# A change to a kernel

A Trainium2 kernel in raw Bass. Each change is traced through the code before it is run; then its result is given, and at the end why.

## The inputs

The reference program's inputs, by name, type and shape:

~~~text
x: float32 [625, 1024]
src: int32 [20000]
dst: int32 [20000]
edge_type_2: int32 [20000]
edge_type_8: int32 [20000]
L0_gnn_ln_weight: float32 [1024]
L0_gnn_W_rel: float32 [2, 1024, 286]
L0_gnn_W_root: float32 [1024, 286]
L0_gnn_conv_bias: float32 [286]
L0_gnn_wo_weight: float32 [286, 1024]
L1_gnn_weight: float32 [8, 1024, 1024]
L1_gnn_root: float32 [1024, 1024]
L1_gnn_bias: float32 [1024]
L1_gnn_w_gate: float32 [2048, 1024]
L1_gnn_b_gate: float32 [1024]
~~~

## The kernel

This version passes the check below. Parts that the changes do not touch are left out, as marked.

~~~python
import math
from contextlib import ExitStack
import concourse.bass as bass
from concourse import mybir
ALU = mybir.AluOpType
ACT = mybir.ActivationFunctionType
AX = mybir.AxisListType
F32 = mybir.dt.float32
F16 = mybir.dt.float16
I32 = mybir.dt.int32
RMAX = bass.bass_isa.ReduceOp.max
P = 128
NODES, D = 625, 1024
NT = -(-NODES // P)
NPAD = NT * P
TAIL = NODES - (NT - 1) * P
EVEN = TAIL // 16 * 16
DC = D // P
HALF = D // 2
F = 286
FC = -(-F // P)
FPAD = FC * P
R0, R1 = 2, 8
EDGES = 20000
RUN = 160
EP = EDGES // RUN
# ... lines 27 to 32 stand in the diff
NWIN = NPAD // PAIR
PCOLS = PAIR * REL_ALL
MCOLS = NT * PCOLS
BANK_WINS = 5
BANK_NODES = BANK_WINS * PAIR
BANK_COLS = NT * BANK_NODES * REL_ALL
BANKS = NPAD // BANK_NODES
BATCH = 2 * BANK_WINS
# ... lines 41 to 47 stand in the diff
EXP_MASK = 0x7F800000
EXP_ONE = 1 << 23
EXP_LEAST = 27
X_GAIN = 2.0 ** 9
PROD_GAIN = 2.0 ** -17
X1_GAIN = 2.0 ** 8
PROD1_GAIN = 2.0 ** -16
EPS_RMS, EPS_LN = 1e-6, 1e-5
U_W0, U_WO, U_ROOT, U_REL = 0, 1, 2, 4
F3 = (1 + R0) * F
# ... lines 58 to 62 left out
KB = DC // 2
# ... lines 64 to 73 left out
def build(nc, x_d, src_d, dst_d, t2_d, t8_d, lnw_d, wrel_d, wroot_d, cb_d, wo_d,
          w1_d, root_d, b1_d, wg_d, bg_d, out_d):
    with ExitStack() as ctx:
# ... lines 77 to 80 left out
        def sem(name):
            return ctx.enter_context(nc.semaphore(name))
# ... lines 83 to 85 left out
        xT = sb("xT", [P, 2, DC, NPAD], F16)
        stage = sb("stage", [P, 2, DC * HALF], F32)
        wsplit = sb("wsplit", [P, RING_W, 2, KB * FB], F16)
        key_mem = sb("key_mem", [P, HALF], F32)
        p_mem = sb("p_mem", [P, 2 * NT * HALF], F32)
        vec = sb("vec", [P, D], F32)
        convb = sb("convb", [P, F], F32)
        ident = sb("ident", [P, P], F32)
        iota_lo = sb("iota_lo", [P, P], F16)
        win_key = sb("win_key", [P, MCOLS], F16)
        win_row = sb("win_row", [P, NWIN], F16)
        neg_row = sb("neg_row", [1, P], F16)
        firsts = sb("firsts", [EP, KT + 1], F32)
        tops = sb("tops", [EP, KT], I32)
        ones = sb("ones", [P, 1], F16)
        eps = sb("eps", [P, 4], F32)
        flag = sb("flag", [1, 1], I32)
        spare = sb("spare", [P, 1], F32)
        rcnt0 = sb("rcnt0", [P, R0, NT], F32)
        rcnt = sb("rcnt", [P, R1, NT], F32)
        sc = sb("sc", [P, 4, 4], I32)
        rows = sb("rows", [P, 2, 4, NT], I32)
# ... lines 108 to 110 left out
        lnw = sb("lnw", [DC, P], F32)
        lnwT = sb("lnwT", [P, DC], F32)
        w0_scale = sb("w0_scale", [P, DC], F32)
        am0 = sb("am0", [P, DC], F32)
        ar0 = sb("ar0", [P, DC], F32)
# ... lines 116 to 121 left out
        coef0 = sb("coef0", [P, R0, NT], F32)
# ... lines 123 to 131 left out
        w_cnt = R0 * NT * NPAD // 2
        cnt = cu_mem[:, 0:w_c8 + w_cnt].bitcast(F16).rearrange("p (r s n) -> p r s n", r=REL_ALL, s=NT)
        cnt8, cnt2 = cnt[:, 0:R1, :, :], cnt[:, R1:REL_ALL, :, :]
        acc0 = u_mem[:, w_cnt:w_cnt + NT * FPAD].rearrange("p (t f) -> p t f", t=NT)
        us = c_mem[:, 0:2 * NT * D].bitcast(F32).rearrange("p (t d) -> p t d", t=NT)
        uT = c_mem[:, 2 * NT * D:4 * NT * D].rearrange("p (a c n) -> p a c n", a=2, c=DC)
        def p_f16(at, parts, *shape):
            n = math.prod(shape)
            v = p_mem[0:parts, at:at + n // 2].bitcast(F16)
            names = "abc"[:len(shape)]
            return v.rearrange(f"p ({' '.join(names)}) -> p {' '.join(names)}", **dict(zip(names, shape)))
        lo_at, key_at = 0, BATCH * P
        spread_at = key_at + BATCH * MCOLS
        any_at = spread_at + NWIN * REL_ALL // 2
        base_at = any_at + BANK_COLS // 2
        kf_at = ANY_RING * ANY * (P + BANK_COLS) // 2
        oh_lo = p_f16(lo_at, P, 2, BATCH, P)
        oh_key = p_f16(key_at, P, 2, BATCH, MCOLS)
# ... lines 150 to 156 stand in the diff
        any_key = p_f16(any_at, P, BANK_COLS)
        any_base = p_mem[:, base_at:base_at + BANKS]
        any_f = p_mem[0:EP, kf_at:kf_at + 3 * RUN].rearrange("p (e a) -> p e a", a=3)
        ring_lo = p_f16(0, EP, ANY_RING, ANY, P)
        ring_key = p_f16(ANY_RING * ANY * P // 2, EP, ANY_RING, ANY, BANK_COLS)
        fields = key_mem[0:EP, :].bitcast(F16).rearrange("p (a e) -> p a e", a=4)
        LOW, DST64, KEY8, KEY2 = range(4)
        st_mem = stage[:, :, :].rearrange("p s w -> p (s w)")
        w_q = NT * R0 * F // 2
        q_part = [st_mem[:, a * w_q:(a + 1) * w_q].bitcast(F16).rearrange("p (s f) -> p s f", s=NT) for a in range(2)]
        root_stage = xT[:, :, :, :].rearrange("p a c n -> p (a c n)")[:, 0:2 * DC * HALF].bitcast(F32)
        w0_land = u_mem[:, w_cnt:w_cnt + DC // 2 * F3 // 2].bitcast(F16).rearrange("p (c f) -> p c f", c=DC // 2)
        wo_at = 2 * DC * HALF - FC * D
# ... lines 170 to 172 left out
        yT = p_mem[:, 0:FC * NPAD].bitcast(F16).rearrange("p (a c n) -> p a c n", a=2, c=FC)
        elu_tmp = p_mem[:, FC * NPAD:FC * NPAD + NT * F].rearrange("p (t f) -> p t f", t=NT)
        p_land = p_mem[:, 4 * KB * FB:4 * KB * FB + KB * FB // 2].bitcast(F16)
# ... lines 176 to 180 left out
        s_tot = [p_mem[:, n * w_s:(n + 1) * w_s].rearrange("p (c n) -> p c n", c=KB) for n in range(4)]
# ... lines 182 to 184 left out
        p_part = [[p_mem[:, s * w_p + a * w_p // 2:s * w_p + (a + 1) * w_p // 2].bitcast(F16).rearrange(
            "p (t f) -> p t f", t=NT) for a in range(2)] for s in range(2)]
        zx = [p_mem[:, s * w_p:(s + 1) * w_p].rearrange("p (t f) -> p t f", t=NT) for s in range(2)]
        e_at = DC * F3
        edges = st_mem[0:EP, e_at:e_at + 4 * SPAN].bitcast(I32).rearrange("p (a e) -> p a e", a=4)
        edges_end = st_mem[96:EP, e_at:e_at + 4 * SPAN].bitcast(I32).rearrange("p (a e) -> p a e", a=4)
        DST, SRC, TYPE8, TYPE2 = range(4)
        lo_at16 = 2 * DC * F3
        lo_spread = sp_mem[:, lo_at16:lo_at16 + NWIN * SUB].rearrange("p (j b) -> p j b", b=SUB)
        sc_f, rows_f = sc[:, :, :].bitcast(F32), rows[:, :, :, :].bitcast(F32)
        psP = ps("psP", [P, NT, 512], F32)
        psA = ps("psA", [P, 2, 512], F32)
        psC = ps("psC", [P, 512], F32)
# ... lines 198 to 200 left out
        nodes_loaded = sem("nodes_loaded")
        types_loaded = sem("types_loaded")
        lnw_loaded = sem("lnw_loaded")
        lnwT_ready = sem("lnwT_ready")
# ... lines 205 to 209 left out
        consts_ready = sem("consts_ready")
        pool_steps = sem("pool_steps")
        pool_turns = sem("pool_turns")
        dve_steps = sem("dve_steps")
        seed_ready = sem("seed_ready")
        ones_ready = sem("ones_ready")
        starts_ready = sem("starts_ready")
        fields_ready = sem("fields_ready")
# ... lines 218 to 224 stand in the diff
        onehot_ready = sem("onehot_ready")
        win_counted = sem("win_counted")
        win_copied = sem("win_copied")
        any_keys = sem("any_keys")
        any_ready = sem("any_ready")
        any_used = sem("any_used")
        any_copied = sem("any_copied")
        lnw_turned = sem("lnw_turned")
# ... lines 233 to 309 left out
        def unit_weights(i):
            st, hi, lo = flat_weights(i)
            c = FC if i == U_WO else DC
            return [v.rearrange("p (c f) -> p c f", c=c) for v in (st, hi, lo)]
        def flat_weights(i):
            if i == U_W0:
                n = DC * F3
# ... lines 317 to 321 left out
        def raw_block(i, slot, k, f):
            v = stage_of(i, slot).rearrange("p (c f) -> p c f", c=DC)
# ... lines 324 to 331 left out
                return t_block(0)
            if n == T2:
                return t_block(1)
            return raw_block(i, slot, *{B11: (0, 0), B12: (0, 1), B21: (1, 0), B22: (1, 1), T4: (1, 0)}[n])
        TDIFF = {T1: 1, T2: 2, T4: 3, T3: 4}
        def scale_col(i, slot):
# ... lines 338 to 345 stand in the diff
                    for b in range(2):
                        batch(2 * it + (k0 + b), (k0 + b) % 2)
                k0 = k1 - (k1 - k0) % 2
            for k in range(k0, k1):
                batch(k, k % 2)
        GATE = [(0, 0), (1, 0), (0, 1), (1, 1)] + [(t, h) for t in range(2, NT) for h in range(2)]
        def gate_turn(n):
            t, h = GATE[n]
            return 2 * t + h
        REL = U_REL
# ... lines 356 to 367 stand in the diff
            for t in range(2):
                sp.dma_start(x[:, t, :], x_d[t * P:(t + 1) * P, :]).then_inc(x_loaded[t], 16)
            sp.dma_start(lnw[:, :], lnw_d.rearrange("(c p) -> c p", p=P)).then_inc(lnw_loaded, 16)
            for t in range(2, NT - 1):
                sp.dma_start(x[:, t, :], x_d[t * P:(t + 1) * P, :]).then_inc(x_loaded[t], 16)
            sp.wait_ge(x_padded, 1)
# ... lines 374 to 379 left out
            for a in range(2):
                part = slice(a * DC // 2, (a + 1) * DC // 2)
# ... lines 382 to 385 left out
            def load(i, slot, src):
                if not (isinstance(i, int) and i - 2 < U_REL):
                    sp.wait_ge(wlo_ready, weight_blocks(i - 1))
                sp.dma_start(stage[:, slot, :].rearrange("p (c f) -> p c f", c=DC), src).then_inc(stage_full[slot], 16)
            sp.wait_ge(w0_lo, DC)
# ... lines 391 to 395 left out
            sp.dma_start(stage_of(U_ROOT, 0).rearrange("p (c f) -> p c f", c=DC),
# ... lines 397 to 399 left out
            sp.wait_ge(agg0_full, NT * R0)
            w1_v = w1_d.rearrange("r (c p) f -> p (r c) f", p=P)
            sp.wait_ge(wsum_ready, 5)
            load(U_REL, 0, w1_v[:, 0:DC, 0:HALF])
# ... lines 404 to 407 left out
            load(U_REL + 1, 1, w1_v[:, 0:DC, HALF:D])
            with sp.Fori(1, R1) as r:
                for h in range(2):
                    load(U_REL + 2 * r + h, h, w1_v[:, bass.ts(r, DC), h * HALF:(h + 1) * HALF])
# ... lines 412 to 429 left out
        def _(pool):
            nc.gpsimd.memset(ident[:, :], 0.0).then_inc(pool_steps, 1)
            pool.wait_ge(pool_steps, 1)
            nc.gpsimd.affine_select(out=ident[:, :], in_=ident[:, :], compare_op=ALU.not_equal, fill=1.0, base=0,
                                    pattern=[[-1, P]], channel_multiplier=1).then_inc(consts_ready, 1)
            loose = dict(channel_multiplier=0, allow_small_or_imprecise_dtypes=True)
            def window_keys(out, nodes, n_types, types):
                v = out.rearrange("p (h n r) -> p h n r", h=NT, n=nodes)
                nc.gpsimd.iota(v[:, :, :, types], pattern=[[8, NT], [64, nodes], [1, n_types]],
                               base=0, **loose).then_inc(consts_ready, 1)
            nc.gpsimd.iota(iota_lo[:, :], pattern=[[1, P]], base=0, **loose).then_inc(consts_ready, 1)
            window_keys(win_key[:, :], PAIR, R1, slice(0, R1))
            window_keys(win_key[:, :], PAIR, R0, slice(R1, REL_ALL))
            window_keys(any_key, BANK_NODES, R1, slice(0, R1))
            window_keys(any_key, BANK_NODES, R0, slice(R1, REL_ALL))
            nc.gpsimd.iota(any_base, pattern=[[64 * BANK_NODES, BANKS]], base=0, **loose).then_inc(consts_ready, 1)
            pool.wait_ge(seed_ready, 4)
            nc.gpsimd.partition_all_reduce(spare[:, :], eps[:, 3:4], P, RMAX).then_inc(consts_ready, 1)
# ... lines 448 to 451 left out
            pool.wait_ge(w0_sums, DC // 2 + 1)
            pool.sem_inc(pool_turns, 1)
            nc.gpsimd.partition_all_reduce(ar0[:, :], am0[:, :], P, RMAX).then_inc(max_ready, 1)
            pool.wait_ge(w0_lo, DC)
            nc.gpsimd.memset(unit_weights(U_WO)[0][:, FC - 1, :], 0.0).then_inc(wo_padded, 1)
            unit_max(U_WO, 1, 1)
            with pool.Fori(1, UNITS // 2) as k:
# ... lines 459 to 461 left out
        def _(act):
            load_edges(act, ((TYPE8, t8_d), (TYPE2, t2_d)), types_loaded)
            act.wait_ge(seed_ready, 4)
            nc.scalar.activation(std[:, 0, 0:1], eps[:, 3:4], ACT.Sqrt, bias=eps[:, 0:1])
            def square_x(t):
                act.wait_ge(x_loaded[t], 16 if t < NT - 1 else 32)
                nc.scalar.activation(xs[:, t, :], x[:, t, :], ACT.Square, accum_out=ss[:, t:t + 1]).then_inc(sumsq_ready, 1)
# ... lines 469 to 480 stand in the diff
                for g in range(2):
                    n = 2 * NT * k + 2 * t + g
                    act.wait_ge(turned, n + 1)
                    nc.scalar.activation(dst[:, 0, 4 * g:4 * g + 4, t * P:(t + 1) * P],
                                         psA[:, g, :].rearrange("p (c n) -> p c n", c=4),
                                         ACT.Copy, scale=gain).then_inc(turned_hi, 1)
# ... lines 487 to 489 left out
            def wo_high():
# ... lines 491 to 493 left out
                nc.scalar.activation(hi, st, ACT.Copy, scale=sc_f[:, scale_col(U_WO, 1), 2:3]).then_inc(wo_hi, 1)
            def weight_sum(i, slot, loads):
                act.wait_ge(stage_full[slot], loads)
                st = stage_of(i, slot)
                for n in range(4):
                    part = slice(n * KB * FB, (n + 1) * KB * FB)
# ... lines 500 to 510 left out
            def raw_high(i, slot):
                act.wait_ge(scale_step, 4 * i + 4)
                for n, (k, f) in enumerate(RAW):
# ... lines 514 to 516 left out
                    nc.scalar.activation(split_block(b % RING_W, 0), raw_block(i, slot, k, f), ACT.Copy,
                                         scale=sc_f[:, scale_col(i, slot), 2:3]).then_inc(whi_ready, 1)
            def step_high(j, slot, n, first=False):
# ... lines 520 to 525 left out
                nc.scalar.activation(split_block(n, 0), step_block(REL, slot, n), ACT.Copy,
                                     scale=sc_f[:, scale_col(REL, slot), 2:3]).then_inc(whi_ready, 1)
            def copy_bank(m, bank, copied):
                src = psP[:, bank, 0:BANK_COLS].rearrange("p (s n r) -> p r s n", s=NT, n=BANK_NODES)
                nc.scalar.activation(cnt[:, :, :, bass.ts(m, BANK_NODES)], src, ACT.Copy).then_inc(copied, 1)
# ... lines 531 to 534 left out
            def copy_batches(k0, k1):
                by_twos(act, k0, k1, copy_batch)
            def copy_any():
                with act.Fori(0, BANKS // 2) as it:
                    for b in range(2):
                        act.wait_ge(any_used, (2 * it + (b + 1)) * (RUN // ANY) + ANY_RING)
                        copy_bank(2 * it + b, b, any_copied)
            def q_high(t, h):
                act.wait_ge(q_full, 2 * t + h + 1)
                src, cols = ((psA[:, 0, F:FH], slice(0, FH - F)), (psA[:, 1, 0:FH], slice(FH - F, F3 - F)))[h]
                nc.scalar.activation(q_part[0][:, t, cols], src, ACT.Copy, scale=PROD_GAIN).then_inc(q_hi, 1)
            st0, hi0, _ = unit_weights(U_W0)
            def w0_sums_first():
                act.wait_ge(lnwT_ready, 1)
                act.wait_ge(w0_loaded[0], 48)
                for c in range(DC // 2):
                    nc.scalar.activation(w0_land[:, c, :], st0[:, c, :], ACT.Abs, scale=lnwT[:, c:c + 1],
                                         accum_out=am0[:, c:c + 1]).then_inc(w0_sums, 1)
# ... lines 553 to 583 stand in the diff
                        copy_batch(k, b)
                    if n % 2:
                        q_high(t, n // 2)
            copy_tile(0)
            with act.Fori(1, NT - 1) as t:
# ... lines 589 to 594 stand in the diff
            wo_high()
            def elu_exponential(t):
                act.wait_ge(agg0_done, R0 * t + R0)
                nc.scalar.activation(elu_tmp[:, t, :], acc0[:, t, 0:F], ACT.Exp, bias=eps[:, 2:3]).then_inc(elu_exp, 1)
            def y_high(t):
                act.wait_ge(y_turned, t + 1)
                nc.scalar.activation(yT[:, 0, :, t * P:(t + 1) * P],
                                     psA[:, t % 2, 0:FPAD].rearrange("p (c n) -> p c n", c=FC), ACT.Copy).then_inc(y_hi, 1)
# ... lines 603 to 631 left out
            for n, ready in ((0, 1), (1, 3), (2, 4)):
                act.wait_ge(stot_ready, ready)
                nc.scalar.activation(s_mem[:, n, 0, :, :], s_tot[n], ACT.Copy).then_inc(s_hi, 1)
# ... lines 635 to 640 left out
            nc.scalar.activation(xT[:, 0, 0:KB, 2 * P:4 * P], s_tot[3], ACT.Copy).then_inc(s_hi, 1)
# ... lines 642 to 644 left out
            def bank(n):
                return psP[:, n, :].rearrange("p (t f) -> p t f", t=2)
            def rel_step(j, slot, loads, settled=True, ahead=True):
                hi = p_part[slot][0]
                def high(dst, src, gain=1.0):
                    nc.scalar.activation(dst, src, ACT.Copy, scale=gain).then_inc(p_hi, 1)
                act.wait_ge(prod, STEPS * j + 1)
                nc.scalar.activation(p1_tmp, bank(0), ACT.Copy, scale=PROD1_GAIN).then_inc(p1_ready, 1)
# ... lines 653 to 658 left out
                high(hi[:, 0:2, 0:FB], bank(0), PROD1_GAIN)
# ... lines 660 to 668 left out
                high(hi[:, 4, :], psP[:, 4, :], PROD1_GAIN)
# ... lines 670 to 677 left out
            with act.Fori(0, R1 - 2) as k:
# ... lines 679 to 681 left out
            def gate_first(h):
# ... lines 683 to 689 left out
                nc.scalar.activation(zx[h][:, 2:4, 0:FB], bank(0), ACT.Copy,
# ... lines 691 to 698 left out
            for t in range(NT):
                nc.scalar.activation(us[:, t, :], u[:, t, :], ACT.Copy, scale=rows_f[:, 1, 2, t:t + 1]).then_inc(us_ready, 1)
# ... lines 701 to 721 left out
        def _(pe):
            pe.wait_ge(consts_ready, 1)
            pe.wait_ge(starts_ready, 1)
            def gather(out, *parts):
                terms = [(fields[:, a, k * STEP:k * STEP + P], starts[:, k, :]) for a in parts for k in range(KT)]
# ... lines 727 to 732 left out
            gather(psC[:, 0:NWIN], LOW).then_inc(low_gathered, 1)
            pe.wait_ge(fields_ready, 3)
            gather(psP[:, 4, 0:NWIN], DST64, KEY8).then_inc(keys_gathered, 1)
            pe.wait_ge(fields_ready, 4)
            gather(psP[:, 3, 0:NWIN], DST64, KEY2).then_inc(keys_gathered, 1)
            def turn(k, t, src, ready):
                pe.wait_ge(ready, t + 1)
                for g in range(2):
# ... lines 741 to 743 left out
                    for c in range(4):
                        last = nc.tensor.transpose(psA[:, g, c * P:(c + 1) * P],
                                                   src[:, t, (4 * g + c) * P:(4 * g + c + 1) * P], ident[:, :])
                    last.then_inc(turned, 1)
            def count_batch(k, b):
                pe.wait_ge(onehot_ready, k + 1)
                for i in range(2):
                    pe.wait_ge(win_copied, 2 * k + (i + 1))
                    out = psP[:, 2 * b + i, 0:BANK_COLS].rearrange("p (s n r) -> p s (n r)", s=NT, n=BANK_NODES)
# ... lines 753 to 758 left out
            def count_batches(k0, k1):
                by_twos(pe, k0, k1, count_batch)
            def count_any():
                def quad(bank, q, first):
                    pe.wait_ge(any_ready, q + 1)
                    slot = q % ANY_RING
                    for e in range(ANY):
                        last = nc.tensor.matmul(psP[:, bank, 0:BANK_COLS], ring_lo[:, slot, e, :], ring_key[:, slot, e, :],
                                                start=(first and e == 0), stop=False, skip_group_check=True)
                    last.then_inc(any_used, 1)
                with pe.Fori(0, BANKS // 2) as it:
                    for b in range(2):
                        q0 = (2 * it + b) * (RUN // ANY)
                        pe.wait_ge(any_copied, 2 * it + (b + 1))
                        quad(b, q0, True)
                        with pe.Fori(1, RUN // ANY) as p:
                            quad(b, q0 + p, False)
            def product(out, lhs, i, t, cols, part=None):
                _, hi, lo = unit_weights(i)
                chunks = FC if i == U_WO else DC
                for c in part or range(chunks):
                    for a, w, first in ((0, hi, c == 0), (0, lo, False), (1, hi, False)):
                        last = nc.tensor.matmul(out, lhs[:, a, c, bass.ts(t, P)], w[:, c, cols],
                                                start=first, stop=(c == chunks - 1 and a == 1))
                return last
            def raw_product(out, lhs, i, t):
                s0 = weight_blocks(i) % RING_W
                out = out.rearrange("p (k f) -> p k f", k=2)
                for c in range(DC):
                    s, cols = s0 + 2 * (c // KB), slice(c % KB * FB, (c % KB + 1) * FB)
                    for a, b, first in ((0, 0, c == 0), (0, 1, False), (1, 0, False)):
                        last = nc.tensor.matmul(out, lhs[:, a, c, bass.ts(t, P)], wsplit[:, s:s + 2, b, cols],
                                                start=first, stop=(c == DC - 1 and a == 1))
# ... lines 792 to 795 left out
            def count_tile(t, count_first=True):
                for n in range(4):
                    h, a = n // 2, n % 2
                    if count_first:
                        for k, b in block_batches(t, n):
                            count_batch(k, b)
                    if a == 0:
                        pe.wait_ge(q_done, 3 * t + (2 + h))
                    pe.wait_ge(w0_lo, (a + 1) * DC // 2)
                    pe.wait_ge(turned_split, 2 * NT)
                    last = product(psA[:, h, 0:FH], xT, U_W0, t, slice(h * FH, (h + 1) * FH),
                                   range(a * DC // 2, (a + 1) * DC // 2))
                    if a:
                        last.then_inc(q_full, 1)
# ... lines 810 to 834 stand in the diff
                    for s in range(NT):
                        last = nc.tensor.matmul(degrees[:, r, t:t + 1], counts[:, s, t * P:(t + 1) * P], ones[:, :],
                                                start=(s == 0), stop=(s == NT - 1))
                return last
            def degrees8(r0, r1):
                for r in range(r0, r1):
                    degree(r, cnt8[:, r, :, :]).then_inc(deg_full, 1)
            pe.wait_ge(win_copied, BANKS + 4)
            with pe.If(wrong_order >= 1):
                count_any()
                pe.wait_ge(any_copied, BANKS + 2)
            pe.wait_ge(lnwT_ready, 1)
            for r in range(R0):
# ... lines 848 to 852 left out
            def aggregate0(t):
                for r in range(R0):
                    n = R0 * t + r
                    if n >= 3:
                        pe.wait_ge(agg0_done, n - 2)
                    for s in range(NT):
                        for a in range(2):
                            last = nc.tensor.matmul(psP[:, 2 + n % 3, 0:F], cnt2[:, r, s, t * P:(t + 1) * P],
# ... lines 861 to 863 left out
            def turn_y(t):
# ... lines 865 to 867 left out
                for c in range(FC):
                    last = nc.tensor.transpose(psA[:, t % 2, c * P:(c + 1) * P], acc0[:, t, c * P:(c + 1) * P], ident[:, :])
                last.then_inc(y_turned, 1)
            def wo_product(t):
# ... lines 872 to 874 left out
                else:
                    pe.wait_ge(agg0_done, NT * R0)
                pe.wait_ge(y_hi, t + 1)
                pe.wait_ge(y_lo, t + 1)
                for n in range(2 * t, 2 * t + 2):
                    if n >= NT:
                        pe.wait_ge(wo_added, n - NT + 1)
                    product(psP[:, n % NT, :], yT, U_WO, t, slice(n % 2 * HALF, (n % 2 + 1) * HALF)).then_inc(wo_full, 1)
            def root_product(t):
# ... lines 884 to 887 left out
                raw_product(psP[:, t, :], xT, U_ROOT, t).then_inc(root_full, 1)
# ... lines 889 to 917 left out
            def seven(j, turns=()):
                first = isinstance(j, int) and j == 0
                gate = isinstance(j, int) and j == 2 * R1 + 1
                def part(n, bank, col, lhs, first, done=False):
                    for tt in range(len(lhs)):
                        for c in range(KB):
                            for a, b in ((0, 0), (0, 1), (1, 0)):
                                last = nc.tensor.matmul(psP[:, bank, (col + tt) * FB:(col + tt + 1) * FB], lhs[tt](a, c),
# ... lines 926 to 934 left out
                Z, X, Y, W, V = range(NT)
# ... lines 936 to 954 left out
                part(T2, X, 0, s_tiles(S2), True).then_inc(prod, 1)
# ... lines 956 to 969 left out
                part(T3, X, 0, s_tiles(S3), False).then_inc(prod, 1)
# ... lines 971 to 995 left out
            for t in range(NT):
                pe.wait_ge(root_done, t + 1)
                raw_product(psP[:, t, :], xT, U_ROOT + 1, t).then_inc(root_full, 1)
# ... lines 999 to 1004 left out
            with pe.Fori(0, R1 - 2) as k:
# ... lines 1006 to 1019 left out
            def gate_product(n):
# ... lines 1021 to 1027 left out
                raw_product(psP[:, n % NT, :], uT, U_GU + h, t).then_inc(z_full, 1)
# ... lines 1029 to 1040 left out
        def _(dve):
# ... lines 1042 to 1061 left out
            for cols, v in ((slice(RUN, RUN + 48), PAD_LOW), (slice(RUN + 48, SPAN), PAD_HIGH)):
                nc.vector.memset(edges_end[:, :, cols], v).then_inc(edges_padded, 1)
            for n, v in enumerate((EPS_RMS, EPS_LN, -1.0, EPS_LN / 4)):
                nc.vector.memset(eps[:, n:n + 1], v).then_inc(seed_ready, 1)
            nc.vector.memset(row_tmp, 1.0).then_inc(ones_ready, 1)
            nc.vector.memset(neg_row[:, :], -64.0).then_inc(ones_ready, 1)
            nc.vector.memset(ones[:, :], 1.0).then_inc(ones_ready, 1)
            dve.wait_ge(ones_ready, 3)
# ... lines 1070 to 1076 stand in the diff
            for k in range(KT + 1):
                last = ts(below[:, k, :], win_row[0:EP, :], firsts[:, k:k + 1], None, ALU.is_gt)
            step(last)
            tt(starts, below[:, 0:KT, :], below[:, 1:KT + 1, :], ALU.subtract).then_inc(starts_ready, 1)
# ... lines 1081 to 1087 stand in the diff
                dve.wait_ge(low_gathered, 1)
                nc.vector.tensor_copy(lo_spread[:, j0:j1, :],
                                      psC[:, j0:j1].unsqueeze(2).broadcast_to([P, j1 - j0, SUB])).then_inc(low_spread, 1)
                dve.wait_ge(low_spread, n)
            def norm_x(t):
                dve.wait_ge(rms_std_ready, t + 1)
                step(nc.vector.reciprocal(rstd[:, 0, t:t + 1], std[:, 0, t:t + 1]))
                ts(xs[:, t, :], x[:, t, :], rstd[:, 0, t:t + 1], None, ALU.mult).then_inc(xs_ready, 1)
            def order_checks():
                step(ts(tops[:, :], dst[:, STEP:RUN + 1:STEP], 1, None, ALU.bitwise_or))
                tt(wrong[:, 0:RUN], dst[:, 0:RUN], dst[:, 1:RUN + 1], ALU.is_gt).then_inc(wrong_ready, 1)
                tt(wrong[:, RUN:RUN + KT], tops[:, :], dst[:, P - 1:SPAN:STEP], ALU.is_ge).then_inc(wrong_ready, 1)
# ... lines 1100 to 1107 left out
            def unit_scale(i, slot, shape_of=None):
# ... lines 1109 to 1113 left out
                else:
                    nc.vector.tensor_reduce(asum[:, slot:slot + 1], ar[:, slot, :], AX.X, ALU.add).then_inc(asum_ready, 1)
                    dve.wait_ge(asum_ready, i - 1)
                    top = asum[:, slot:slot + 1]
                for k, f in enumerate(exponents([sc[:, c, a:a + 1] for a in range(4)], top.bitcast(I32))):
# ... lines 1119 to 1155 left out
            low_table = iota_lo[:, :].rearrange("p (a b) -> p a b", b=SUB).unsqueeze(1).broadcast_to([P, BATCH, P // SUB, SUB])
            key_table = win_key[:, :].rearrange("p (a r) -> p a r", r=REL_ALL).unsqueeze(1).broadcast_to(
                [P, BATCH, NT * PAIR, REL_ALL])
            def onehot_batch(k, b):
                dve.wait_ge(win_counted, 2 * k + 2)
                low = lo_spread[:, bass.ts(k, BATCH), :].unsqueeze(2).broadcast_to([P, BATCH, P // SUB, SUB])
                key = key_spread[:, bass.ts(k, BATCH), :].unsqueeze(2).broadcast_to([P, BATCH, NT * PAIR, REL_ALL])
                tt(oh_lo[:, b, :, :].rearrange("p j (a b) -> p j a b", b=SUB), low_table, low, ALU.is_equal)
                tt(oh_key[:, b, :, :].rearrange("p j (a r) -> p j a r", r=REL_ALL), key_table, key,
                   ALU.is_equal).then_inc(onehot_ready, 1)
            def onehot_batches(k0, k1):
                by_twos(dve, k0, k1, onehot_batch)
            def onehot_any():
                e = slice(0, RUN)
# ... lines 1170 to 1173 left out
                table = any_key[0:EP, :].rearrange("p (a r) -> p a r", r=REL_ALL)
                with dve.Fori(0, BANKS) as g:
                    base = any_base[0:EP, bass.ts(g, 1)]
                    with dve.Fori(0, RUN // ANY) as p:
                        q = g * (RUN // ANY) + p
                        dve.wait_ge(any_used, q + 1)
                        slot = q % ANY_RING
                        for n in range(ANY):
                            i = (ANY * p).with_bounds(min_val=0, max_val=RUN - ANY) + n
                            ts(ring_lo[:, slot, n, :], iota_lo[0:EP, :], any_f[:, i, 0:1], None, ALU.is_equal)
                            key = ring_key[:, slot, n, :].rearrange("p (a r) -> p a r", r=REL_ALL)
                            for a, types in ((1, slice(0, R1)), (2, slice(R1, REL_ALL))):
                                last = ts(key[:, :, types], table[:, :, types], base, any_f[:, i, a:a + 1],
                                          ALU.add, ALU.is_equal)
                        last.then_inc(any_ready, 1)
            def first_sums(t, h):
                dve.wait_ge(q_hi, 2 * t + (h + 1))
                if h == 0:
                    stt(acc0[:, t, 0:F], psA[:, 0, 0:F], ci[:, 0:1], convb[:, :], ALU.mult, ALU.add).then_inc(q_done, 1)
                src, cols = ((psA[:, 0, F:FH], slice(0, FH - F)), (psA[:, 1, 0:FH], slice(FH - F, F3 - F)))[h]
                stt(q_part[1][:, t, cols], src, PROD_GAIN, q_part[0][:, t, cols], ALU.mult, ALU.subtract).then_inc(q_done, 1)
            st0, hi0, lo0 = unit_weights(U_W0)
# ... lines 1196 to 1235 stand in the diff
            unit_scale(U_W0, 0)
            dve.wait_ge(scale_step, 3)
            ts(w0_scale[:, :], lnwT[:, :], sc_f[:, U_W0, 2:3], None, ALU.mult).then_inc(w0_scaled, 1)
            nc.vector.memset(acc0[:, :, F:FPAD], 0.0).then_inc(acc_padded, 1)
            dve.wait_ge(scale_step, 4)
            step(ts(ci[:, 0:1], sc_f[:, U_W0, 3:4], 1.0 / X_GAIN, None, ALU.mult))
            step(ts(ci[:, 1:2], ci[:, 0:1], 1.0 / PROD_GAIN, None, ALU.mult))
# ... lines 1243 to 1259 stand in the diff
                        for k, b in block_batches(t, n):
                            onehot_batch(k, b)
                    if n == 0 and not first:
                        first_sums(t - 1, 1)
# ... lines 1264 to 1271 stand in the diff
            unit_scale(U_WO, 1)
            dve.wait_ge(deg0_full, 1)
            rc0 = rcnt0[:, :, :].rearrange("p r t -> p (r t)")
            step(ts(rc0, psC[:, R1 * NT:(R1 + R0) * NT], 1.0, None, ALU.max))
            step(nc.vector.reciprocal(rc0, rc0))
            step(ts(coef0[:, :, :].rearrange("p r t -> p (r t)"), rc0, ci[:, 1:2], None, ALU.mult))
            dve.wait_ge(acc_padded, 1)
            dve.wait_ge(q_done, 3 * NT + 3)
            def agg0_add(t):
                for r in range(R0):
                    n = R0 * t + r
# ... lines 1283 to 1285 left out
                    stt(acc0[:, t, 0:F], psP[:, 2 + n % 3, 0:F], coef0[:, r, t:t + 1], acc0[:, t, 0:F],
                        ALU.mult, ALU.add).then_inc(agg0_done, 1)
            def elu_end(t0, t1):
# ... lines 1289 to 1292 left out
                step(nc.vector.tensor_reduce(rowmax[:, 0, t0:t1], acc0[:, t0:t1, 0:F], AX.X, ALU.max))
                row_scales([rows[:, 0, a, t0:t1] for a in range(4)], rowmax[:, 0, t0:t1].bitcast(I32), least=127)
# ... lines 1295 to 1326 left out
            for t in range(NT):
                for h in range(2):
# ... lines 1329 to 1332 left out
                    stt(xv, psP[:, n % NT, :], cy[:, t:t + 1], xv, ALU.mult, ALU.add).then_inc(wo_added, 1)
# ... lines 1334 to 1349 left out
            def root_out(h, t):
                k = NT * h + t + 1
                dve.wait_ge(root_full, k)
                stt(u[:, t, h * HALF:(h + 1) * HALF], psP[:, t, :], ci[:, 3:4], vec[:, h * HALF:(h + 1) * HALF],
# ... lines 1354 to 1380 left out
            def bank(n):
                return psP[:, n, :].rearrange("p (t f) -> p t f", t=2)
            def rel_step(j, slot, agg=None, ahead=True):
                hi, lo = p_part[slot]
                left, right, low_rows, high_rows = slice(0, FB), slice(FB, HALF), slice(0, 2), slice(2, 4)
# ... lines 1386 to 1395 left out
                stt(p16_tmp, bank(1), PROD1_GAIN, p1_tmp, ALU.mult, ALU.add).then_inc(p16_ready, 1)
                step_low(j + 1, 1 - slot, 1)
                rest(1, low_rows, left, bank(0), PROD1_GAIN)
# ... lines 1399 to 1403 left out
                stt(p1_tmp, bank(1), PROD1_GAIN, p1_tmp, ALU.mult, ALU.add).then_inc(p167_ready, 1)
                dve.wait_ge(p167_ready, j + 1)
                stt(c22[:, :, :], bank(2), PROD1_GAIN, p1_tmp, ALU.mult, ALU.add).then_inc(c22_ready, 1)
# ... lines 1407 to 1409 left out
                stt(p1_tmp, bank(3), PROD1_GAIN, p1_tmp, ALU.mult, ALU.add).then_inc(c21_ready, 1)
# ... lines 1411 to 1413 left out
                stt(p16_tmp, bank(2), PROD1_GAIN, p16_tmp, ALU.mult, ALU.add).then_inc(c12_ready, 1)
                rest(4, 4, slice(0, HALF), psP[:, 4, :], PROD1_GAIN)
# ... lines 1416 to 1460 left out
            step(ts(rc, psC[:, 0:R1 * NT], 1.0, None, ALU.max))
# ... lines 1462 to 1470 left out
            with dve.Fori(0, R1 - 2) as k:
# ... lines 1472 to 1474 left out
            def bias_of(h, f):
                return vec[:, h * HALF + f * FB:h * HALF + (f + 1) * FB].unsqueeze(1).broadcast_to([P, 2, FB])
# ... lines 1477 to 1480 left out
            def gate_16(h):
# ... lines 1482 to 1484 left out
                stt(zx[h][:, 0:2, FB:HALF], bank(1), f, zx[h][:, 2:4, 0:FB], ALU.mult, ALU.add).then_inc(p16_ready, 1)
            def gate_11(h):
                j, f = 2 * R1 + h, gate_f[:, h:h + 1]
                dve.wait_ge(prod, STEPS * j + 3)
                stt(zx[h][:, 0:2, 0:FB], bank(0), f, bias_of(h, 0), ALU.mult, ALU.add)
            def gate_22(h):
# ... lines 1491 to 1493 left out
                stt(left, bank(1), f, left, ALU.mult, ALU.add).then_inc(p167_ready, 1)
                dve.wait_ge(p167_ready, j + 1)
                stt(right, bank(2), f, left, ALU.mult, ALU.add).then_inc(c22_ready, 1)
            def gate_21(h):
# ... lines 1498 to 1500 left out
                stt(left, bank(3), f, left, ALU.mult, ALU.add).then_inc(c21_ready, 1)
# ... lines 1502 to 1505 left out
            def gate_12(h):
# ... lines 1507 to 1510 left out
                stt(right, bank(2), f, right, ALU.mult, ALU.add).then_inc(c12_ready, 1)
                stt(zx[h][:, 4, :], psP[:, 4, :], f, vec[:, h * HALF:(h + 1) * HALF], ALU.mult, ALU.add)
# ... lines 1513 to 1541 left out
            for t in range(NT):
                step(nc.vector.tensor_reduce(rowmax[:, 1, t:t + 1], u[:, t, :], AX.X, ALU.max, apply_absolute_value=True))
                if t == 3:
                    gate_16(1)
            row_scales([rows[:, 1, a, :] for a in range(4)], rowmax[:, 1, :].bitcast(I32), row_scaled)
# ... lines 1547 to 1559 left out
            for t in range(NT):
# ... lines 1561 to 1564 left out
                for h in range(2):
                    n = 2 * t + h
                    cols = slice(h * HALF, (h + 1) * HALF)
                    at = GATE.index((t, h))
                    dve.wait_ge(z_full, at + 1)
                    stt(zx[h][:, t, :], psP[:, at % NT, :], cz[:, h, t:t + 1], zx[h][:, t, :], ALU.mult, ALU.add).then_inc(z_done, 1)
# ... lines 1571 to 1598 left out
~~~

## The check

Each version is built for the chip and then run in the instruction-level simulator with its race detector on. The run must end, and the outputs must be finite and agree with the reference within bounds. A version can fail by a data race, a semaphore race, a deadlock, NaN or inf, wrong values, a read of memory that it has not written, or a refusal by the build. The simulator fills memory that was never written with NaN and refuses most reads of bytes that still belong to an earlier tile. The race detector takes semaphore waits and drains, with what follows from them, as order. Queue order serves between TensorE's matmuls and transposes, except in the row-tile case below; on another engine it does not order a compute instruction's write after an earlier compute instruction's read, whatever the distance. It also counts as data races, when nothing orders them, two engines on one PSUM bank and 32-partition quadrant, reads included; two matmuls from different row tiles of one tiling mode into one bank and quadrant; and two Pool instructions in which different Q7 cores both read or both write the same 16 partitions, the cores being counted from each operand's start partition. A wait on an engine's compute instruction covers its earlier compute instructions. Most reads of SBUF or PSUM bytes last written under another tensor's name are refused, padding included.

## Change 1, to the kernel above

~~~diff
--- before.py
+++ after.py
@@ -27,6 +27,7 @@
 STEP = 32
 KT = RUN // STEP
 SPAN = RUN + P - STEP
+ROWS16 = 96
 PAD_LOW, PAD_HIGH = 900, 1000
 REL_ALL = R1 + R0
 PAIR = 2
@@ -41,7 +42,8 @@
 NB = NWIN // BATCH
 SUB = 8
 EARLY = 4 * BATCH
-AHEAD = NB - 4 * (NT + 1)
+FIRST_PART = 3
+AHEAD = NB - 4 * (NT - 1) - 4 * FIRST_PART
 ANY_RING = 2
 ANY = 4
 TOP = 13
@@ -150,7 +152,8 @@
         key_spread = p_f16(spread_at, P, NWIN, REL_ALL)
         below = p_f16(lo_at, EP, KT + 1, NWIN)
         starts = p_f16(key_at, EP, KT, NWIN)
-        hi_int = p_mem[0:EP, spread_at:spread_at + SPAN].bitcast(I32)
+        int_at = (KT + 1) * NWIN // 2
+        hi_int = p_mem[0:EP, int_at:int_at + SPAN].bitcast(I32)
         wrong_at = base_at + BANKS
         wrong = p_f16(wrong_at, EP, RUN + KT + 1)[:, 0:RUN + KT]
         row_tmp = p_mem[:, wrong_at + RUN:wrong_at + RUN + NWIN]
@@ -218,7 +221,8 @@
         low_gathered = sem("low_gathered")
         keys_gathered = sem("keys_gathered")
         low_spread = sem("low_spread")
-        keys_spread = sem("keys_spread")
+        keys8_spread = sem("keys8_spread")
+        keys2_spread = sem("keys2_spread")
         wrong_ready = sem("wrong_ready")
         wrong_counted = sem("wrong_counted")
         flag_ready = sem("flag_ready")
@@ -338,8 +342,8 @@
             return i if i <= U_WO else 2 + slot
         def block_batches(t, n):
             if isinstance(t, int) and t == 0:
-                return [(AHEAD + 2 * n + m, m) for m in range(2)]
-            return [(4 * t + (AHEAD + 4 + n), n % 2)]
+                return [(k, k % 2) for k in range(AHEAD + FIRST_PART * n, AHEAD + FIRST_PART * (n + 1))]
+            return [(4 * t + (NB - 4 * NT + n), n % 2)]
         def by_twos(engine, k0, k1, batch):
             if k1 - k0 > 3:
                 with engine.Fori(0, (k1 - k0) // 2) as it:
@@ -356,12 +360,14 @@
         def slot_load(i):
             return 16 * ((i + 1) // 2)
         def load_edges(engine, arrays, loaded):
+            def span(v, p0, p1):
+                return bass.AP(v.tensor, v.offset + p0 * RUN, [[RUN, p1 - p0], [1, SPAN]])
             for a, v in arrays:
-                engine.dma_start(edges[:, a, 0:RUN], v.rearrange("(p e) -> p e", e=RUN)).then_inc(loaded, 16)
+                engine.dma_start(edges[0:ROWS16, a, :], span(v, 0, ROWS16)).then_inc(loaded, 16)
             engine.wait_ge(edges_padded, 2)
             for a, v in arrays:
-                engine.dma_start(edges[0:EP - 1, a, RUN:SPAN],
-                                 v[RUN:EDGES].rearrange("(p e) -> p e", e=RUN)[:, 0:SPAN - RUN]).then_inc(loaded, 16)
+                engine.dma_start(edges[ROWS16:EP - 1, a, :], span(v, ROWS16, EP - 1)).then_inc(loaded, 16)
+                engine.dma_start(edges[EP - 1:EP, a, 0:RUN], v[EDGES - RUN:EDGES].unsqueeze(0)).then_inc(loaded, 16)
         @block.sync
         def _(sp):
             load_edges(sp, ((DST, dst_d), (SRC, src_d)), nodes_loaded)
@@ -469,12 +475,15 @@
                 act.wait_ge(sumsq_ready, t + 1)
                 nc.scalar.activation(std[:, 0, t:t + 1], ss[:, t:t + 1], ACT.Sqrt, bias=eps[:, 0:1],
                                      scale=1.0 / D).then_inc(rms_std_ready, 1)
-            def spread_keys(j0, j1):
+            def spread_keys_8(j0, j1):
+                act.wait_ge(keys_gathered, 1)
+                nc.scalar.activation(key_spread[:, j0:j1, 0:R1], psP[:, 4, j0:j1].unsqueeze(2).broadcast_to([P, j1 - j0, R1]),
+                                     ACT.Copy).then_inc(keys8_spread, 1)
+            def spread_keys_2(j0, j1):
                 act.wait_ge(keys_gathered, 2)
-                for n, types, bank in ((R1, slice(0, R1), 4), (R0, slice(R1, REL_ALL), 3)):
-                    nc.scalar.activation(key_spread[:, j0:j1, types],
-                                         psP[:, bank, j0:j1].unsqueeze(2).broadcast_to([P, j1 - j0, n]),
-                                         ACT.Copy).then_inc(keys_spread, 1)
+                nc.scalar.activation(key_spread[:, j0:j1, R1:REL_ALL],
+                                     psP[:, 3, j0:j1].unsqueeze(2).broadcast_to([P, j1 - j0, R0]),
+                                     ACT.Copy).then_inc(keys2_spread, 1)
             def split_hi(k, t, dst, gain):
                 if k == 1:
                     act.wait_ge(wlo_ready, 4)
@@ -553,31 +562,25 @@
             def w0_high(a):
                 for c in range(a * DC // 2, (a + 1) * DC // 2):
                     nc.scalar.activation(hi0[:, c, :], st0[:, c, :], ACT.Copy, scale=w0_scale[:, c:c + 1]).then_inc(w0_hi, 1)
-            square_x(0)
-            square_x(1)
-            spread_keys(0, EARLY)
-            square_x(2)
+            for t in range(4):
+                square_x(t)
+            spread_keys_8(0, EARLY)
+            spread_keys_2(0, NWIN)
             split_hi(0, 0, xT, X_GAIN)
-            spread_keys(EARLY, NWIN)
-            square_x(3)
+            square_x(4)
             split_hi(0, 1, xT, X_GAIN)
             copy_batches(0, 1)
-            square_x(4)
             split_hi(0, 2, xT, X_GAIN)
             copy_batches(1, 2)
             split_hi(0, 3, xT, X_GAIN)
             copy_batches(2, 3)
             split_hi(0, 4, xT, X_GAIN)
-            copy_batches(3, 4)
             w0_sums_first()
-            copy_batches(4, 6)
+            copy_batches(3, AHEAD)
+            spread_keys_8(EARLY, NWIN)
             act.wait_ge(w0_scaled, 1)
             w0_high(0)
-            copy_batches(6, 7)
             w0_high(1)
-            copy_batches(7, AHEAD)
-            act.wait_ge(flag_ready, 1)
-            wrong_order = act.value_load(flag[0:1, 0:1], min_val=0, max_val=EP)
             def copy_tile(t):
                 for n in range(4):
                     for k, b in block_batches(t, n):
@@ -589,6 +592,8 @@
                 copy_tile(t)
             act.wait_ge(wo_tail_loaded, 16)
             wo_sum()
+            act.wait_ge(flag_ready, 1)
+            wrong_order = act.value_load(flag[0:1, 0:1], min_val=0, max_val=EP)
             copy_tile(NT - 1)
             with act.If(wrong_order >= 1):
                 copy_any()
@@ -810,25 +815,28 @@
                     if not count_first:
                         for k, b in block_batches(t, n):
                             count_batch(k, b)
+            pe.wait_ge(lnw_loaded, 16)
+            nc.tensor.transpose(psP[:, 2, 0:DC], lnw[:, :], ident[0:DC, 0:DC]).then_inc(lnw_turned, 1)
             turn(0, 0, xs, xs_ready)
             turn(0, 1, xs, xs_ready)
             count_batches(0, 1)
             turn(0, 2, xs, xs_ready)
+            pe.wait_ge(keys2_spread, 1)
+            pe.wait_ge(lnwT_ready, 1)
             count_batches(1, 2)
-            pe.wait_ge(low_spread, 2)
-            pe.wait_ge(lnw_loaded, 16)
-            nc.tensor.transpose(psC[:, 488:488 + DC], lnw[:, :], ident[0:DC, 0:DC]).then_inc(lnw_turned, 1)
             turn(0, 3, xs, xs_ready)
             count_batches(2, 3)
             turn(0, 4, xs, xs_ready)
+            count_batches(3, AHEAD)
+            count_tile(0, count_first=False)
             pe.wait_ge(wrong_ready, 2)
+            pe.wait_ge(low_spread, 2)
             nc.tensor.matmul(psC[0:1, 0:RUN + KT], ones[0:EP, :], wrong, start=True, stop=True).then_inc(wrong_counted, 1)
-            count_batches(3, AHEAD)
+            with pe.Fori(1, NT - 1) as t:
+                count_tile(t)
             pe.wait_ge(flag_ready, 1)
             wrong_order = pe.value_load(flag[0:1, 0:1], min_val=0, max_val=EP)
-            count_tile(0, count_first=False)
-            with pe.Fori(1, NT) as t:
-                count_tile(t)
+            count_tile(NT - 1)
             degrees = psC[:, 0:(R1 + R0) * NT].rearrange("p (r t) -> p r t", t=NT)
             def degree(r, counts):
                 for t in range(NT):
@@ -1070,7 +1078,7 @@
             step(nc.vector.tensor_tensor_scan(row_tmp, row_tmp, row_tmp, 0.0, ALU.mult, ALU.add))
             step(ts(win_row[:, :], row_tmp, float(PAIR), -float(PAIR), ALU.mult, ALU.add))
             nc.vector.memset(x[:, NT - 1, :], 0.0).then_inc(x_padded, 1)
-            dve.wait_ge(nodes_loaded, 64)
+            dve.wait_ge(nodes_loaded, 96)
             dst, src = edges[:, DST, :], edges[:, SRC, :]
             step(nc.vector.tensor_copy(firsts[:, :], dst[:, 0:RUN + 1:STEP]))
             step(nc.vector.memset(firsts[0:1, 0:1], -1.0))
@@ -1081,7 +1089,7 @@
             step(ts(hi_int, src, 4, 8 * (NT + 2), ALU.logical_shift_right, ALU.bitwise_and))
             stt(fields[:, LOW, :], hi_int, -16.0, src, ALU.mult, ALU.add).then_inc(fields_ready, 1)
             ts(fields[:, DST64, :], dst, 64.0, None, ALU.mult).then_inc(fields_ready, 1)
-            dve.wait_ge(types_loaded, 64)
+            dve.wait_ge(types_loaded, 96)
             tt(fields[:, KEY8, :], hi_int, edges[:, TYPE8, :], ALU.add).then_inc(fields_ready, 1)
             tt(fields[:, KEY2, :], hi_int, edges[:, TYPE2, :], ALU.add).then_inc(fields_ready, 1)
             def spread_low(j0, j1, n):
@@ -1196,40 +1204,36 @@
             def split_x_lo(*tiles):
                 for t in tiles:
                     split_lo(0, t, xT, X_GAIN)
-            norm_x(0)
-            norm_x(1)
-            spread_low(0, EARLY, 1)
-            dve.wait_ge(consts_ready, 7)
-            dve.wait_ge(keys_spread, 2)
-            onehot_batches(0, 1)
-            norm_x(2)
-            split_x_lo(0)
-            onehot_batches(1, 2)
-            spread_low(EARLY, NWIN, 2)
-            norm_x(3)
-            split_x_lo(1)
-            onehot_batches(2, 3)
-            norm_x(4)
-            split_x_lo(2)
-            onehot_batches(3, 4)
-            dve.wait_ge(lnw_turned, 1)
-            nc.vector.tensor_copy(lnwT[:, :], psC[:, 488:488 + DC]).then_inc(lnwT_ready, 1)
-            split_x_lo(3)
-            order_checks()
-            dve.wait_ge(keys_spread, 4)
-            onehot_batches(4, 5)
-            split_x_lo(4)
-            onehot_batches(5, 6)
             def w0_sums_second():
                 half = slice(DC // 2, DC)
                 dve.wait_ge(w0_loaded[1], 48)
                 step(nc.vector.tensor_reduce(am0[:, half], st0[:, half, :], AX.X, ALU.add, apply_absolute_value=True))
                 step(tt(am0[:, half], am0[:, half], lnwT[:, half], ALU.mult))
                 stt(am0[:, half], am0[:, half], -1.0, am0[:, half], ALU.mult, ALU.max).then_inc(w0_sums, 1)
+            norm_x(0)
+            norm_x(1)
+            spread_low(0, EARLY, 1)
+            dve.wait_ge(lnw_turned, 1)
+            nc.vector.tensor_copy(lnwT[:, :], psP[:, 2, 0:DC]).then_inc(lnwT_ready, 1)
+            dve.wait_ge(consts_ready, 7)
+            dve.wait_ge(keys8_spread, 1)
+            dve.wait_ge(keys2_spread, 1)
+            onehot_batches(0, 1)
+            norm_x(2)
+            split_x_lo(0)
+            onehot_batches(1, 2)
+            norm_x(3)
+            split_x_lo(1)
+            onehot_batches(2, 3)
+            norm_x(4)
+            split_x_lo(2)
+            onehot_batches(3, AHEAD)
+            split_x_lo(3)
+            order_checks()
+            split_x_lo(4)
+            dve.wait_ge(lnwT_ready, 1)
             w0_sums_second()
-            dve.wait_ge(wrong_counted, 1)
-            nc.vector.tensor_reduce(flag[:, :], psC[0:1, 0:RUN + KT], AX.X, ALU.max).then_inc(flag_ready, 1)
-            onehot_batches(6, 7)
+            spread_low(EARLY, NWIN, 2)
             dve.wait_ge(lnwT_ready, 1)
             dve.wait_ge(max_ready, 1)
             step(nc.vector.tensor_reduce(ar[:, 0, 0:1], ar0[:, :], AX.X, ALU.add))
@@ -1243,17 +1247,16 @@
             dve.wait_ge(convb_loaded, 16)
             step(ts(convb[:, :], convb[:, :], 1.0, None, ALU.add))
             dve.wait_ge(w0_scaled, 1)
-            onehot_batches(7, 9)
+            dve.wait_ge(keys8_spread, 2)
+            onehot_batches(AHEAD, AHEAD + 2)
             def w0_low(a):
                 for c in range(a * DC // 2, (a + 1) * DC // 2):
                     dve.wait_ge(w0_hi, c + 1)
                     stt(lo0[:, c, :], st0[:, c, :], w0_scale[:, c:c + 1], hi0[:, c, :], ALU.mult, ALU.subtract).then_inc(w0_lo, 1)
             w0_low(0)
-            onehot_batches(9, 11)
+            onehot_batches(AHEAD + 2, AHEAD + 3)
             w0_low(1)
-            onehot_batches(11, AHEAD + 4)
-            dve.wait_ge(flag_ready, 1)
-            wrong_order = dve.value_load(flag[0:1, 0:1], min_val=0, max_val=EP)
+            onehot_batches(AHEAD + 3, AHEAD + 2 * FIRST_PART)
             def onehot_tile(t, first=False):
                 for n in range(4):
                     if not (first and n < 2):
@@ -1264,8 +1267,18 @@
                     if n == 2:
                         first_sums(t, 0)
             onehot_tile(0, first=True)
-            with dve.Fori(1, NT) as t:
+            onehot_batch(AHEAD + 4 * FIRST_PART, 0)
+            first_sums(0, 1)
+            dve.wait_ge(wrong_counted, 1)
+            nc.vector.tensor_reduce(flag[:, :], psC[0:1, 0:RUN + KT], AX.X, ALU.max).then_inc(flag_ready, 1)
+            for n in range(1, 4):
+                onehot_batch(AHEAD + 4 * FIRST_PART + n, n % 2)
+                if n == 2:
+                    first_sums(1, 0)
+            with dve.Fori(2, NT) as t:
                 onehot_tile(t)
+            dve.wait_ge(flag_ready, 1)
+            wrong_order = dve.value_load(flag[0:1, 0:1], min_val=0, max_val=EP)
             first_sums(NT - 1, 1)
             with dve.If(wrong_order >= 1):
                 onehot_any()
~~~

### Trace

1. Inventory, in diff order.
 - Constants: ROWS16=96, FIRST_PART=3, and AHEAD = 32-16-12 = 4 (was 8).
 - `hi_int` moves inside `p_mem`.
 - `keys_spread` splits into `keys8_spread` and `keys2_spread`.
 - `block_batches` gives tile 0 three batches per quarter.
 - `load_edges` issues three DMAs per array.
 - ACT splits the key spreading in two and reorders its prologue. Its flag load moves later.
 - On PE, the lnw transpose goes to psP bank 2 with new waits, the order matmul follows tile 0, and the flag is loaded before the last tile.
 - On DVE, the edge waits become 96, the prologue is reordered, part of tile 1 is peeled for the flag reduce, and the loop starts at 2.

2. Edge DMAs. `span(v,0,96)` has a last element at 95*160+255 = 15455. `span(v,96,124)` ends at 123*160+255 = 19935, below 20000. Row 124 takes elements 19840..19999. The memsets write rows 96..124, columns 160..255. The first DMA writes rows 0..95 only and needs no wait. The others follow `engine.wait_ge(edges_padded, 2)`. Row 124 keeps its 900/1000 padding because its DMA writes 0:RUN. Six DMAs per queue give 96, matching both waits. The overlap is in the source only, and the Trainium skill's DMA page allows a source to repeat. Every edge byte is written before the DVE reads.

3. `hi_int` now sits at words 960..1215 of `p_mem`. `below` ends at 6*320/2 = 960 and `starts` begins at 1280, so neither is touched. Is it overwritten by `oh_lo`, slot 1 (words 640..1279), while KEY2 still reads it? KEY2 increments `fields_ready` to 4. PE waits for 4 and raises `keys_gathered` to 2, ACT waits for 2 and raises `keys2_spread`, and the DVE waits for that before `onehot_batches(0, 1)`. The write after read is ordered across engines. ACT can now write `key_spread` (2280..3879) after KEY8 alone, and `hi_int` no longer lies there.

4. Key spreading. Bank 4 holds KEY8 and bank 3 KEY2. Counting uses bank `2*b + i`, so banks 0..3. Batch 0 uses banks 0 and 1. Batch 1 writes bank 3 only after `pe.wait_ge(keys2_spread, 1)`, by when ACT has read all 320 columns. Bank 4 is read again by `spread_keys_8(EARLY, NWIN)`. Its next printed writer is `aggregate0`, after PE waited for `win_copied` at 68, which ACT raises after that read. The DVE reads windows 0..39 for batches 0..3 while ACT writes 40..319, disjoint bytes. Batch 4 waits for `keys8_spread` 2. Its low fields come from `spread_low(EARLY, NWIN, 2)`, with its own wait inside.

5. The lnw transpose: [8,128] to [128,8] in psP bank 2, with `ident` covered by `consts_ready`. The DVE copies it out and raises `lnwT_ready`. PE waits for that before batch 1 writes bank 2. The skill's PSUM page makes bank and quadrant the unit of collision; ACT is then in banks 3 and 4, the DVE in bank 2. `w0_sums_second` reads `lnwT` after the added same-engine wait.

6. Batch numbers. Tile 0 gives 4..6, 7..9, 10..12, 13..15. Tile 1 gives 16..19, tile 4 gives 28..31. The total is 32, and slots follow k%2. The DVE issues 0..3, 4..5, 6, 7..9, 10..15, then 16..19 peeled, then t=2..4: none missing or doubled.

7. Can the prologue deadlock? From `BANKS + 4` and the first waits, `win_copied` starts from 4; the seeding lines are left out. ACT squares 0..3, then spreads after PE's gathers, which wait for `consts_ready` 1, `starts_ready` 1 and `fields_ready`. `split_hi(0,0)` needs turn 0, which needs `norm_x(0)`. `square_x(4)` precedes `split_hi(0,1)`, and `norm_x(4)` comes later. One-hot 2 needs batch 0 counted, after turn 1. One-hot 3 needs batch 1, after turn 2, whose predecessors `split_x_lo(1)` and `split_hi(0,1)` are already queued. PE's batch 3 needs the copy of batch 1, which ACT does before `split_hi(0,3)`. It closes.

8. The dangerous place is one-hot 6, between `w0_low(0)` and `w0_low(1)`. It waits for `win_counted` 14, batch 4. PE counts batch 4 after tile 0's first product, which needs `w0_lo` 4 and `turned_split` 10; both precede one-hot 6. Batch 4 needs copies of 0..2, done before `w0_high`. Batch 5 needs copy 3, also done. Batch 6 needs copy 4, which ACT makes after `w0_high(1)`, a routine that needs only `w0_scaled`.
 One-hot 9 waits for 20, batch 7. That follows the n=1 product with `w0_lo` 8, met by `w0_low(1)`. One-hot 12 needs batch 10, after the n=2 product with `q_done` 3, which fits the three-increment offset of the closing `3 * NT + 3`.

9. Tile 0 to tile 1. `first_sums(0,0)` needs `q_hi` 1, after copies 7..9. One-hot 15 needs batch 13, in n=3. One-hot 16 needs batch 14. `first_sums(0,1)` needs copies 13..15 and their counts, with all sixteen one-hots issued. Tile 1's first product waits for `q_done` 5 = 3+2, its third quarter for 6. `first_sums(1,0)` after one-hot 18 needs copies 16 and 17. In the loop at t=2 the batch is 20 and `first_sums(1,1)` follows, as it should.

10. Order flag. PE's matmul waits for `wrong_ready` 2 and `low_spread` 2, so psC is free of the DVE's low reads. `wrong` occupies words 4194..4276, past `key_spread` and `any_base` and before `row_tmp` at 4354. A printed view that overlaps it, `p_land` (4096..4607), also covers live `any_key` words, so a use of it before the fallback is not supported by the printed lines. The DVE waits for `wrong_counted` after batch 16 is made, and PE reaches the matmul after tile 0, with one-hots through 15 enough. The reduce raises `flag_ready`; PE waits for it before degrees rewrite psC, ACT before its load.

11. Is `dst` still intact at `order_checks`? `lo_spread` starts at f16 element 13728 of `sp_mem`, after the W0 split halves, not in `stage`. If it shared `stage`, it would already have destroyed `dst` under the old order, where both spreads preceded the checks. Wo's load and padding reach the edge words only after `w0_lo` 8, a DVE increment later than the checks.

12. Moved ACT work. `w0_sums_first` still follows `split_hi(0, 4)`, so all `xs` turns are over. The pool's `w0_sums` total stays 4+1. Its `max_ready` feeds the DVE without needing batch 4 or later.

13. Weighing: no fault was found. The riskiest access is the early KEY8 spread beside KEY2's read of `hi_int`, closed by `int_at`; the riskiest wait is one-hot 6, closed by `w0_low(0)` standing before it. Hidden seeding and weight-load lines leave some doubt. The forecast is a pass.

Verdict before the run: it passes the check (chance of passing: 85 in 100).

### Result

The version passed the check. It also gave the right result on a Trainium2 chip.

## Why change 1 passed

A near version failed with a data race:

~~~text
RaceCondition: Single-core race (core 0)
WRITE(p_mem) without proper synchronization with prior op READ(p_mem) which is DVE instruction #26, but this WRITE is only synchronized with DVE instructions through #25.
Prior Instruction I-5688 : DVE TensorTensor out=[dt.float16@key_mem_set+768:[[1024, 125], [1, 256]]] in=[dt.int32@p_mem_set+2280:[[5120, 125], [1, 256]], dt.int32@stage_set+7632:[[8192, 125], [1, 256]]] op=AluOpType.add  update:S[fields_ready]++1
[cut]
~~~

From that version to this one (the hunks that bear on the fault; 7 others are left out):

~~~diff
--- before.py
+++ after.py
@@ -153,5 +153,6 @@
         below = p_f16(lo_at, EP, KT + 1, NWIN)
         starts = p_f16(key_at, EP, KT, NWIN)
-        hi_int = p_mem[0:EP, spread_at:spread_at + SPAN].bitcast(I32)
+        int_at = (KT + 1) * NWIN // 2
+        hi_int = p_mem[0:EP, int_at:int_at + SPAN].bitcast(I32)
         wrong_at = base_at + BANKS
         wrong = p_f16(wrong_at, EP, RUN + KT + 1)[:, 0:RUN + KT]
~~~

The easiest place to break was the early key spreading. `spread_keys_8` waits only for `keys_gathered` 1. PE raises that after `fields_ready` 3, which covers the KEY8 add but not the KEY2 add, and KEY2 still reads `hi_int`. The old `spread_keys` waited for 2, which kept `hi_int` safe at `spread_at`.

The line that holds now is `int_at = (KT + 1) * NWIN // 2`. `hi_int` takes words 960 to 1215, between `below` (ends at 960) and `starts` (from 1280), and outside `key_spread` (2280 to 3879). The later overwrite by `oh_lo` slot 1 (640 to 1279) follows the DVE's wait for `keys2_spread`.

In the near version `hi_int` began at `spread_at` = 1280 + 1000 = 2280, the `p_mem_set+2280` of the message. The named read is the KEY2 add: its second input at 7632 = 6864 + 3*256 is TYPE2. The write is cut off; it is likely ACT's first `spread_keys_8`, ordered after DVE instruction #25, likely the KEY8 add, and not after #26.

The deciding rule comes from the message and the check: a write needs a wait that covers the earlier read on another engine. The chip result of the near version is not run.

The trace in hindsight. The forecast was right. Step 3 decided it: it placed `hi_int` at 960 to 1215, saw that ACT may write `key_spread` "after KEY8 alone", and followed the KEY2 read through to `keys2_spread`. Step 13 named the same access as the riskiest. 

Steps 7 to 9 lean on starting values of `win_copied`, `win_counted` and `q_done` that are left out, inferred from printed waits. Step 11 leans on the unseen home of `sp_mem` and on `stage_of`. Step 12 leans on the unseen placement of `xs` against `w0_land`. The pass settles for the simulator the doubts about the prologue's progress and the flag's later path through psC.

To carry over. When one wait is split so that a writer may start after the first of several gathers, list every buffer that shares the written words and check that each reader is covered by the weaker wait. Where a scratch view is moved instead, check its new words against both its neighbours and the later owner of those words.
